# A change to a kernel

A Trainium2 kernel in raw Bass. Each change is traced through the code before it is run; then its result is given, and at the end why.

## The kernel

This version passes the check below. Parts that the changes do not touch are left out, as marked.

~~~python
import math
from contextlib import ExitStack
import concourse.bass as bass
from concourse import mybir
def build(nc, x, cond, l1_wx, l1_wh, l1_b, w_theta, w_phi, w_g,
          l2_wx, l2_wh, l2_b, f_w1, f_b1, f_w2, f_b2, out):
    f32 = mybir.dt.float32
    bf16 = mybir.dt.bfloat16
    f16 = mybir.dt.float16
    ALU = mybir.AluOpType
    ACT = mybir.ActivationFunctionType
    NB, T, D = x.shape
    H = D
    LAT = w_theta.shape[0]
    P = 128
    CH = P // NB
    NCH = T // CH
    ITER = NCH // 2
# ... lines 19 to 28 stand in the diff
    i32 = mybir.dt.int32
    EXPONENT = 0x7F800000
    ctx = ExitStack()
    with ctx:
        def sb(name, shape, dt=f32):
            return ctx.enter_context(nc.sbuf_tensor(name, shape, dt))
        def ps(name):
            return ctx.enter_context(nc.psum_tensor(name, [P, 512], f32))
        def sem(name):
            return ctx.enter_context(nc.semaphore(name))
        x_rows = sb("x_rows", [P, 2, D])
        xT = sb("xT", [P, NCH + 1, P])
        x2T = sb("x2T", [P, NCH + 1, P])
        xin = sb("xin", [P, 2, P])
        xres = sb("xres", [P, 2, P])
        ident = sb("ident", [P, P])
        ones = sb("ones", [P, P])
        wx = [sb(f"wx{n}", [P, 4 * H]) for n in (1, 2)]
        wh = [sb(f"wh{n}", [P, 4 * H]) for n in (1, 2)]
        bias = [sb(f"bias{n}", [P, 4 * H]) for n in (1, 2)]
        cond_rows = sb("cond_rows", [NB, H])
        h0 = sb("h0", [P, NB])
# ... lines 51 to 56 left out
        units = sb("units", [P, 2])
        exponent = sb("exponent", [P, 1], i32)
# ... lines 59 to 65 stand in the diff
        wtp = sb("wtp", [P, 2, D])
        wg_rows = sb("wg_rows", [P, D])
        proj = sb("proj", [P, 2, D])
        w1 = sb("w1", [P, NJ * P])
        w2 = sb("w2", [P, NJ, D])
        b1 = sb("b1", [P, NJ])
# ... lines 72 to 78 stand in the diff
        warm_w = sb("warm_w", [P, P], bf16)
        warm_x = sb("warm_x", [P, 512], bf16)
        zeros = sb("zeros", [P, 2 * P], bf16)
        ring = sb("ring", [P, STEPS, NB])
        hist = sb("hist", [P, 2, P])
        hist_late = sb("hist_late", [P, NB, T - STEPS])
        rows = sb("rows", [P, 2, 2 * D])
        rows_t = sb("rows_t", [P, NB, 2 * D])
# ... lines 87 to 89 left out
        batch_of = sb("batch_of", [NB, P])
        same_batch = sb("same_batch", [P, 2 * P])
        scores = sb("scores", [P, 2 * P])
# ... lines 93 to 107 stand in the diff
        rows_loaded = [sem("rows_loaded0"), sem("rows_loaded1")]
        x_transposed = sem("x_transposed")
        xT_kept = sem("xT_kept")
        cond_transposed = sem("cond_transposed")
        wtp_cleared = sem("wtp_cleared")
        bias1_cleared = sem("bias1_cleared")
# ... lines 114 to 123 stand in the diff
        bias2_cleared = sem("bias2_cleared")
        set2_ready = sem("set2_ready")
# ... lines 126 to 132 stand in the diff
        h_inputs = [sem("h_inputs1"), sem("h_inputs2")]
        scale_made = [sem("scale_made1"), sem("scale_made2")]
# ... lines 135 to 138 left out
        o_done = [sem("o_done1"), sem("o_done2")]
        c_ready = [sem("c_ready1"), sem("c_ready2")]
        h_ready = [sem("h_ready1"), sem("h_ready2")]
        hi_ready = [sem("hi_ready1"), sem("hi_ready2")]
# ... lines 143 to 151 stand in the diff
        outer_ready = sem("outer_ready")
        p_kept = sem("p_kept")
# ... lines 154 to 166 left out
        x2_projected = sem("x2_projected")
# ... lines 168 to 174 left out
        def gate_cols(g):
            return slice(g * H, (g + 1) * H)
        x_ctb = x.rearrange("b (c t) d -> c t b d", t=CH)
        out_tb = out.rearrange("b (c t) d -> c t b d", t=CH)
        def h_unit(layer):
            return scale[layer][:, 0:1]
        def w_unit(layer):
            return scale[layer][:, 1:2]
        def h_back(layer):
            return scale[layer][:, 2:3]
        def pair_back(layer):
            return scale[layer][:, 3:4]
        def part(layer, which, g):
            return wh_parts[layer][:, which, gate_cols(g)]
        def rest_of_first(g):
            nc.vector.scalar_tensor_tensor(out=part(0, 1, g), in0=wh[0][:, gate_cols(g)], scalar=w_unit(0),
                                           in1=part(0, 0, g), op0=ALU.mult, op1=ALU.subtract
# ... lines 192 to 198 stand in the diff
        def _(sp):
            sp.dma_start(x_rows[:, 0, :], x_ctb[0]).then_inc(rows_loaded[0], 16)
            sp.dma_start(cond_rows[:], cond).then_inc(cond_loaded, 16)
            sp.wait_ge(bias1_cleared, 1)
            sp.dma_start(bias[0][0:1, :], l1_b.unsqueeze(0)).then_inc(bias1_loaded, 16)
# ... lines 204 to 206 left out
            def move_rows(c, slot):
                sp.wait_ge(rows_kept, c + 3 + (c == NCH - 1))
                sp.dma_start(rows_t[c * CH:(c + 1) * CH, :, :], rows[:, slot, :]).then_inc(rows_moved[slot], 16)
            for c in range(NCH):
                if c < NCH - 1:
                    sp.wait_ge(x_transposed, c + 1)
                    sp.dma_start(x_rows[:, c % 2, :], x_ctb[min(c + 2, NCH - 1)]).then_inc(rows_loaded[c % 2], 16)
# ... lines 214 to 221 left out
            sp.wait_ge(x2_done, NB // 2)
            def bring(i, half):
                c = i * 2 + half
                sp.wait_ge(y_ready, c)
                sp.dma_start(xres[:, half:half + 1, :], x2T[:, bass.ds(c, 1), :]).then_inc(xres_loaded[half], 16)
                sp.wait_ge(x2_projected, c)
                sp.dma_start(xin[:, 1 - half:2 - half, :], x2T[:, bass.ds(c + 1, 1), :]
                             ).then_inc(xin_loaded[1 - half], 16)
            def store(c, slot, count):
                sp.wait_ge(y_copied, count + 1)
                sp.dma_start(out_tb[c], y_sb[:, slot, :]).then_inc(y_stored[slot], 16)
            sp.dma_start(xres[:, 1, :], x2T[:, 1, :]).then_inc(xres_loaded[1], 16)
# ... lines 234 to 246 left out
            for slot in range(2):
                sp.wait_ge(y_stored[slot], 16 * (NCH // 2 + 1 + slot))
        @block.gpsimd
        def _(pool):
# ... lines 251 to 259 left out
            nc.gpsimd.memset(bias[1][:], 0.0).then_inc(bias2_cleared, 1)
            pool.wait_ge(bias2_cleared, 1)
            pool.dma_start(bias[1][0:1, :], l2_b.unsqueeze(0)).then_inc(weights2_loaded, 16)
            pool.dma_start(wx[1][:], l2_wx).then_inc(weights2_loaded, 16)
            pool.dma_start(wh[1][:], l2_wh).then_inc(wh2_loaded, 16)
            pool.dma_start(w1[:], f_w1).then_inc(weights2_loaded, 16)
            pool.dma_start(w2[:], f_w2.rearrange("(j p) d -> p j d", p=P)).then_inc(weights2_loaded, 16)
            pool.dma_start(b1[:], f_b1.rearrange("(j p) -> p j", p=P),
                           allow_slow_non_contiguous=True).then_inc(weights2_loaded, 16)
# ... lines 269 to 296 stand in the diff
                    nc.tensor.matmul(bank[:, :], warm_w[:], warm_x[:], start=True, stop=True)
            def initial(layer, g):
                return nc.tensor.matmul(step_out(0, 0, g), wh[layer][:, gate_cols(g)], h0[:], start=False,
                                        stop=True, skip_group_check=True)
            def add_zeros(n, layer, count):
                pe.wait_ge(o_done[layer], count)
                for _ in range(n):
                    nc.tensor.matmul(bankV[:, :], zeros[:, 0:P], warm_x[:], start=False, stop=True,
                                     skip_group_check=True)
# ... lines 306 to 333 stand in the diff
            pe.wait_ge(ident_ready, 2)
            pe.wait_ge(rows_loaded[0], 16)
# ... lines 336 to 356 stand in the diff
            project_gate(0, 0, GO, xT[:, 0, :]).then_inc(o_ready[0], 1)
            bias_gate(0, 0, GF)
            project_gate(0, 0, GF, xT[:, 0, :]).then_inc(f_ready[0], 1)
# ... lines 360 to 367 left out
            def row_products(half, bank):
                nc.tensor.matmul(bank[:, 0:2 * D], ring[:, CH * half:CH * half + CH, :].rearrange("p t b -> p (t b)"),
# ... lines 370 to 373 left out
            def early_attention(values, c0, q0, n):
                return nc.tensor.matmul(bankV[:, q0:q0 + n], values, scores[:, c0:c0 + n],
                                        start=False, stop=True, skip_group_check=True)
            def rhs(i, p):
                return xT[:, bass.ds(i * 2 + (p + 1), 1), :].rearrange("p c n -> p (c n)")
            def beside1(i, s, first=False, last=False):
                p, t = s // CH, s % CH
                if t == 0:
                    pe.wait_ge(rows_loaded[1 - p], i * 16 + 16 * (p + 1))
                    nc.tensor.transpose(bankU[:, 0:P], x_rows[:, 1 - p, :], ident[:]).then_inc(x_transposed, 1)
                if s == 2 and first:
                    pe.wait_ge(rows_kept, 1)
                    pe.sem_inc(rows_ready, 1)
# ... lines 387 to 398 stand in the diff
                                     ).then_inc(queries_ready, 1)
                if t == 4:
                    pe.wait_ge(queries_kept, i * 2 + (p + 1))
                    pe.wait_ge(rows_kept, i * 2 + (p + 2))
                    score_products(0, ring[:, CH * (1 - p):CH * (2 - p), :].rearrange("p t b -> p (t b)"), 0, 2 * P
# ... lines 404 to 449 stand in the diff
            score_products(0, last_keys, 0, P).then_inc(scores_ready, 1)
# ... lines 451 to 466 stand in the diff
            pe.wait_ge(parts_ready[1], PARTS[1])
            def outer_pair(q):
                if q >= 1:
                    pe.wait_ge(p_kept, q)
                for k in range(2):
                    last = nc.tensor.matmul(bankU[:, P * k:P * k + P],
                                            rows_t[:, 2 * q + k, 0:D], rows_t[:, 2 * q + k, D:2 * D],
                                            start=True, stop=True)
                last.then_inc(outer_ready, 1)
            LATE = T - STEPS
            def attend_pair(q):
# ... lines 478 to 480 left out
                for k in range(2):
                    last = nc.tensor.matmul(bankY[:, LATE * k:LATE * k + LATE],
                                            p_batch[:, 2 * q + k, :],
                                            hist_late[:, 2 * q + k, :], start=True, stop=True)
                last.then_inc(late_attn_ready, 1)
            def ffn_up(half, j, bank=bankU):
                return nc.tensor.matmul(bank[:, P * j:P * j + P],
                                        w1[:, j * P:j * P + P],
                                        ring[:, CH * half:CH * half + CH, :].rearrange("p t b -> p (t b)"),
# ... lines 490 to 494 left out
            for s in range(STEPS):
# ... lines 496 to 502 stand in the diff
                    score_products(0, last_keys, P, P)
                    score_products(P, hist[:, 0, :], P, P).then_inc(scores_ready, 1)
                if s == 1:
                    pe.wait_ge(rows0_kept, 1)
                    pe.wait_ge(scores_kept, NCH + 2)
                    keep_warm(bankY, 2)
                    pe.wait_ge(o_done[1], 2)
                    early_attention(rows[:, 0, D:2 * D], 0, P, P)
                    early_attention(rows0[:], P, P, P).then_inc(early_attn_ready, 1)
                if s == 2:
                    pe.wait_ge(rows_moved[1], 16 * (ITER + 1))
# ... lines 514 to 530 stand in the diff
                    for j in (2 * s - 20, 2 * s - 19):
                        last = ffn_up(0, j)
                    if s == 11:
                        last.then_inc(hidden_ready, 2)
# ... lines 535 to 545 stand in the diff
                    pe.wait_ge(relu_done, 4 + 2)
# ... lines 547 to 553 left out
                    add_zeros(1, 1, s + 1)
# ... lines 555 to 561 stand in the diff
                        keep_warm(bankY, 2)
                        for j in range(2):
                            ffn_up(1 - p, j)
                    if t == 1:
                        for j in range(2, 4):
                            last = ffn_up(1 - p, j)
                        last.then_inc(hidden_ready, 1)
# ... lines 569 to 576 left out
                    if t == 5:
                        pe.wait_ge(relu_done, c * 4 + 4)
                        ffn_down(2)
# ... lines 580 to 593 stand in the diff
            pe.wait_ge(y_copied, NCH + 1)
            residual(xres[:, 1, :])
            pe.wait_ge(hi_ready[1], T)
            for j in range(NJ):
                ffn_up(1, j, UP_BANKS[j]).then_inc(hidden_ready, 1)
            for j in range(NJ):
                if j % 2 == 0:
                    pe.wait_ge(relu_done, 4 * NCH + 1 + j // 2)
                else:
                    pe.wait_ge(relu_act_done, 1 + j // 2)
                last = ffn_down(j)
            last.then_inc(y_ready, 1)
        @block.scalar
        def _(act):
            act.dma_start(wh[0][:], l1_wh).then_inc(wh1_loaded, 16)
            act.dma_start(wx[0][:], l1_wx).then_inc(wx1_loaded, 16)
# ... lines 610 to 612 left out
            nc.scalar.mul(xT[:, 0, :], bankU[:, 0:P], Z_UNIT).then_inc(xT_kept, 1)
            act.wait_ge(cond_transposed, 1)
            nc.scalar.mul(h0[:], bankY[:, 0:NB], Z_UNIT).then_inc(h0_kept, 1)
            def high_parts(layer):
                nc.scalar.mul(wh_parts[layer][:, 0, :], wh[layer][:], w_unit(layer)).then_inc(parts_ready[layer], 1)
            def keep_proj(k):
                if k == 0:
                    act.wait_ge(proj_ready, 1)
                    act.wait_ge(scale_made[0], SCALED)
                    nc.scalar.mul(proj[:, 0, :], bankY[:, 0:P], pair_back(0))
                    nc.scalar.mul(proj[:, 1, :], bankY[:, P:2 * P], h_back(0))
                else:
                    nc.scalar.mul(proj_at[:], bankY[:, 2 * P:3 * P], pair_back(0)).then_inc(rows_kept, 1)
# ... lines 626 to 641 stand in the diff
                if s == 14:
                    nc.scalar.mul(whf[1][:], wh[1][:, gate_cols(GF)], w_unit(1)).then_inc(parts_ready[1], 1)
                if s == 15:
                    nc.scalar.mul(w1[:], w1[:], h_back(1)).then_inc(set2_ready, 1)
            def step(layer, s, n, first=False, opening=False):
                p, t = s // CH, s % CH
                n1 = n + 1
                if opening:
                    act.sem_inc(f_done[layer], 1)
                else:
                    act.wait_ge(f_ready[layer], n1)
# ... lines 653 to 688 stand in the diff
                    nc.scalar.mul(xT[:, bass.ds(c, 1), :].rearrange("p c n -> p (c n)"),
                                  bankU[:, 0:P], Z_UNIT).then_inc(xT_kept, 1)
                if t == 2 and s == 2 and first:
                    act.wait_ge(rows_cleared, 1)
                    nc.scalar.copy(same_batch[:].rearrange("p (c n) -> p c n", c=2),
                                   bankY[:, 3 * P:4 * P].unsqueeze(1).broadcast_to([P, 2, P])).then_inc(rows_kept, 1)
                elif t == 2:
                    keep_rows(p, i, i * 2 + p)
                if t == 3:
                    act.wait_ge(queries_ready, i * 2 + (p + 1))
                    nc.scalar.copy(queries[:], bankU[:, 0:2 * P]).then_inc(queries_kept, 1)
            for s in range(STEPS):
                step(0, s, s, first=s == 0, opening=s == 0)
# ... lines 702 to 709 left out
            for s in range(STEPS):
                step(0, s, (ITER - 1) * STEPS + s)
                beside1(ITER - 1, s, last=s >= CH)
            act.wait_ge(rows_moved[0], ITER * 16 + 16)
            act.wait_ge(rows_ready, NCH + 1)
            nc.scalar.copy(rows[:, 0, D:2 * D], bankU[:, D:2 * D]).then_inc(rows_kept, 1)
            act.wait_ge(rows_ready, NCH + 2)
            nc.scalar.copy(rows[:, 0, 0:D], fbank[1][:, 0:D]).then_inc(rows_kept, 1)
            for s in range(STEPS):
                step(1, s, s, opening=s == 0)
                if s == 0:
# ... lines 721 to 727 stand in the diff
                    nc.scalar.copy(p_batch[:, 2 * q:2 * q + 2, :].rearrange("p a n -> p (a n)"),
                                   bankU[:, 0:2 * D]).then_inc(p_kept, 1)
            with act.Fori(1, ITER) as i:
# ... lines 731 to 737 stand in the diff
                                     bias=b1[:, j:j + 1]).then_inc(relu_act_done, 1)
        @block.vector
        def _(dve):
            nc.vector.memset(warm_w[:], 1.0)
            nc.vector.memset(warm_x[:], 1.0).then_inc(consts_ready, 1)
            nc.vector.memset(bias[0][:], 0.0).then_inc(bias1_cleared, 1)
            nc.vector.memset(ones[:], Z_UNIT)
            nc.vector.memset(zeros[:], 0.0).then_inc(consts_ready, 1)
            nc.vector.memset(ring[:, CH:STEPS, :], 0.0).then_inc(ring_cleared, 1)
# ... lines 747 to 749 left out
            nc.vector.memset(exponent[:], EXPONENT).then_inc(units_set, 1)
# ... lines 751 to 760 stand in the diff
                                        apply_absolute_value=True).then_inc(scale_made[layer], 1)
            def spread_most(layer, made):
                dve.wait_ge(scale_made[layer], made)
                nc.vector.tensor_scalar(w_diag[:], ident[:], w_most[layer][:], 1.0 / Z_UNIT, ALU.mult,
                                        ALU.mult).then_inc(scale_made[layer], 1)
            def top_of(layer, top):
                dve.wait_ge(top_ready[layer], 1)
                nc.vector.tensor_reduce(w_top[:], top, axis=mybir.AxisListType.X, op=ALU.max
                                        ).then_inc(scale_made[layer], 1)
            def power_of(layer, made):
                dve.wait_ge(scale_made[layer], made)
                nc.vector.tensor_tensor(out=w_pow[:].bitcast(i32), in0=w_top[:].bitcast(i32), in1=exponent[:],
                                        op=ALU.bitwise_and).then_inc(scale_made[layer], 1)
                dve.wait_ge(scale_made[layer], made + 1)
                nc.vector.tensor_scalar(w_pow[:], w_pow[:], W_LOW, W_HIGH, ALU.max, ALU.min
                                        ).then_inc(scale_made[layer], 1)
            def inverse_of(layer, made):
                dve.wait_ge(scale_made[layer], made)
                nc.vector.tensor_tensor(out=w_inv[:].bitcast(i32), in0=w_pow[:].bitcast(i32), in1=exponent[:],
                                        op=ALU.bitwise_xor).then_inc(scale_made[layer], 1)
            def units_of(layer, made):
                nc.vector.tensor_scalar(scale[layer][:, 0:1], w_pow[:], 2.0 ** 5 / W_LOW, None,
                                        ALU.mult).then_inc(scale_made[layer], 1)
                dve.wait_ge(scale_made[layer], made)
                nc.vector.tensor_scalar(scale[layer][:, 1:3], units[:], w_inv[:], None,
                                        ALU.mult).then_inc(scale_made[layer], 1)
            def fills_of(layer, made):
                dve.wait_ge(scale_made[layer], made)
                nc.vector.tensor_scalar(unit_fill[layer][:], ones[:, 0:NB], h_unit(layer), 1.0 / Z_UNIT,
                                        ALU.mult, ALU.mult).then_inc(scale_made[layer], 1)
# ... lines 791 to 807 stand in the diff
            fills_of(0, 8)
# ... lines 809 to 815 stand in the diff
                if not opening:
# ... lines 817 to 823 stand in the diff
                    rest_of_first(GI)
                dve.wait_ge(o_done[layer], n1)
                nc.vector.tensor_tensor(out=ogate_h[:], in0=ogate[:], in1=unit_fill[layer][:],
                                        op=ALU.mult).then_inc(h_inputs[layer], 1)
                dve.wait_ge(h_inputs[layer], n * 2 + 2)
                nc.vector.tensor_tensor(out=ring[:, s, :], in0=tanhc, in1=ogate_h[:],
                                        op=ALU.mult).then_inc(h_ready[layer], 1)
                nc.vector.tensor_tensor(out=h_hi[:, s, :], in0=tanhc, in1=ogate_h[:],
                                        op=ALU.mult).then_inc(hi_ready[layer], 1)
                dve.wait_ge(hi_ready[layer], n1)
                nc.vector.tensor_tensor(out=h_lo[:, s, :], in0=ring[:, s, :], in1=h_hi[:, s, :],
                                        op=ALU.subtract).then_inc(lo_ready[layer], 1)
                if first:
                    rest_of_first(GO)
            def keep_scores(n):
                nc.vector.tensor_tensor(out=scores[:, 0:n], in0=bankY[:, 2 * P:2 * P + n], in1=same_batch[:, 0:n],
                                        op=ALU.mult).then_inc(scores_kept, 1)
# ... lines 841 to 861 left out
            for s in range(STEPS):
# ... lines 863 to 868 left out
                if s == 3:
                    dve.wait_ge(scale_made[1], 2)
                    nc.vector.tensor_reduce(w_most[1][:], w_halves[:], axis=mybir.AxisListType.X, op=ALU.max
                                            ).then_inc(scale_made[1], 1)
# ... lines 873 to 891 left out
            dve.wait_ge(scores_ready, NCH + 1)
            keep_scores(P)
            dve.wait_ge(lo_ready[0], T)
            nc.vector.memset(fc_slots, 0.0).then_inc(scan_inputs[1], 1)
            early_x2(0)
            dve.wait_ge(scale_made[1], SCALED + 2)
            def late_x2(q):
                dve.wait_ge(late_attn_ready, q + 1)
                nc.vector.scalar_tensor_tensor(out=late(x2T)[:, 2 * q:2 * q + 2],
# ... lines 901 to 903 left out
                                               op0=ALU.mult, op1=ALU.add).then_inc(x2_done, 1)
# ... lines 905 to 973 left out
~~~

## The check

Each version is built for the chip and then run in the instruction-level simulator with its race detector on. The run must end, and the outputs must be finite and agree with the reference within bounds. A version can fail by a data race, a semaphore race, a deadlock, NaN or inf, wrong values, a read of memory that it has not written, or a refusal by the build. The simulator fills memory that was never written with NaN and refuses most reads of bytes that still belong to an earlier tile.

## Change 1, to the kernel above

~~~diff
--- before.py
+++ after.py
@@ -19,10 +19,9 @@
     STEPS = 2 * CH
     NJ = f_w1.shape[1] // P
     WARM1 = [0, 0, 0, 0, 1, 3, 1, 3]
-    WARM2 = [0, 2, 1, 2, 2, 2, 2, 3]
+    WARM2 = [0, 2, 1, 1, 2, 2, 1, 1]
     GI, GF, GO, GG = range(4)
-    GATES = [GF, GG, GI, GO]
-    GINNER = [GG, GI]
+    SEEDED = [GG, GI, GO]
     SC_OUT = 1.0 / math.sqrt(D)
     Z_UNIT = 2.0 ** 10
     W_LOW, W_HIGH = 2.0 ** 8, 2.0 ** 18
@@ -59,7 +58,7 @@
         scale = [sb(f"scale{n}", [P, 4]) for n in (1, 2)]
         unit_fill = [sb(f"unit_fill{n}", [P, NB]) for n in (1, 2)]
         ogate_h = sb("ogate_h", [P, NB])
-        o_bias = [sb(f"o_bias{n}", [P, P]) for n in (1, 2)]
+        seeds = [sb(f"seeds{n}", [P, 3, P]) for n in (1, 2)]
         wh_parts = [sb(f"wh_parts{n}", [P, 2, 4 * H], f16) for n in (1, 2)]
         wh_rest = sb("wh_rest", [P, 4 * H])
         whf = [sb(f"whf{n}", [P, H]) for n in (1, 2)]
@@ -72,7 +71,7 @@
         b2 = sb("b2", [P, D])
         fgate = sb("fgate", [P, NB])
         ogate = sb("ogate", [P, NB])
-        scan = sb("scan", [P, 98])
+        scan = sb("scan", [P, 4 * NB])
         h_hi = sb("h_hi", [P, STEPS, NB], f16)
         h_lo = sb("h_lo", [P, STEPS, NB], f16)
         warm = sb("warm", [P, 1])
@@ -93,15 +92,19 @@
         p_batch = sb("p_batch", [P, NB, D])
         relu = sb("relu", [P, NJ, P])
         y_sb = sb("y_sb", [P, 2, D])
-        gibank = [ps("gibank0"), ps("gibank1")]
         fbank = [ps("fbank0"), ps("fbank1")]
-        cell = ps("cell")
+        gbank, ibank, cell = ps("gbank"), ps("ibank"), ps("cell")
         bankU, bankV, bankY = ps("bankU"), ps("bankV"), ps("bankY")
-        c_scan, tanhc = cell[:, 0:3 * NB], cell[:, 3 * NB:4 * NB]
-        c_psum = c_scan.rearrange("p (b k) -> p b k", k=3)[:, :, 2]
-        scan_mul, scan_add = scan[:, 0:3 * NB], scan[:, 3 * NB + 1:6 * NB + 1]
-        gi_slots = scan[:, 2:6 * NB + 2].rearrange("p (g b k) -> p g b k", g=2, k=3)[:, :, :, 0]
-        fc_slots = scan_add.rearrange("p (b k) -> p b k", k=3)[:, :, 2]
+        c_scan, tanhc = cell[:, 0:2 * NB], cell[:, 2 * NB:3 * NB]
+        c_psum = c_scan.rearrange("p (b k) -> p b k", k=2)[:, :, 1]
+        scan_mul, scan_add = scan[:, 0:2 * NB], scan[:, 2 * NB:4 * NB]
+        g_slots = scan_mul.rearrange("p (b k) -> p b k", k=2)[:, :, 1]
+        i_slots = scan_add.rearrange("p (b k) -> p b k", k=2)[:, :, 0]
+        fc_slots = scan_add.rearrange("p (b k) -> p b k", k=2)[:, :, 1]
+        def shared_cols(p, g):
+            if g == GO:
+                return bankV[:, (2 + p) * P:(3 + p) * P]
+            return (gbank if g == GG else ibank)[:, p * P:(p + 1) * P]
         ident_ready = sem("ident_ready")
         weights2_loaded = sem("weights2_loaded")
         cond_loaded = sem("cond_loaded")
@@ -114,10 +117,6 @@
         attn_w_loaded = sem("attn_w_loaded")
         proj_ready = sem("proj_ready")
         consts_ready = sem("consts_ready")
-        scan_set = sem("scan_set")
-        wx_ready = sem("wx_ready")
-        wh_ready = sem("wh_ready")
-        bias_ready = sem("bias_ready")
         wx1_loaded = sem("wx1_loaded")
         wh1_loaded = sem("wh1_loaded")
         bias1_loaded = sem("bias1_loaded")
@@ -126,7 +125,8 @@
         h0_kept = sem("h0_kept")
         rows_kept = sem("rows_kept")
         f_ready = [sem("f_ready1"), sem("f_ready2")]
-        gi_ready = [sem("gi_ready1"), sem("gi_ready2")]
+        g_ready = [sem("g_ready1"), sem("g_ready2")]
+        i_ready = [sem("i_ready1"), sem("i_ready2")]
         o_ready = [sem("o_ready1"), sem("o_ready2")]
         f_done = [sem("f_done1"), sem("f_done2")]
         scan_inputs = [sem("scan_inputs1"), sem("scan_inputs2")]
@@ -143,9 +143,9 @@
         lo_ready = [sem("lo_ready1"), sem("lo_ready2")]
         parts_ready = [sem("parts_ready1"), sem("parts_ready2")]
         hist_done = sem("hist_done")
-        o_bias_ready = sem("o_bias_ready")
-        o_bias_kept = sem("o_bias_kept")
-        o_seeded = sem("o_seeded")
+        bias_spread = sem("bias_spread")
+        seeds2_kept = sem("seeds2_kept")
+        seeded = sem("seeded")
         rows_ready = sem("rows_ready")
         rows_cleared = sem("rows_cleared")
         rows_moved = [sem("rows_moved0"), sem("rows_moved1")]
@@ -192,7 +192,7 @@
                                            ).then_inc(parts_ready[0], 1)
         PARTS = [2 + 3, 3 + 2]
         SCALED = 10
-        SET2 = 1 + 2 + 1 + 1 + 1
+        SET2 = 1 + 2 + 1
         def at(eng, value):
             return value if isinstance(value, int) else eng.snap(value)
         @block.sync
@@ -269,28 +269,18 @@
             pool.dma_start(b2[:], f_b2.unsqueeze(0).broadcast_to([P, D])).then_inc(weights2_loaded, 16)
             nc.gpsimd.memset(x2T[:, NCH, :], 0.0).then_inc(set2_ready, 1)
             nc.gpsimd.memset(rows[:, 0, :], 0.0).then_inc(rows_cleared, 1)
-        UP_BANKS = [bankU, cell, gibank[0], fbank[0]]
+        UP_BANKS = [bankU, cell, gbank, fbank[0]]
         @block.tensor
         def _(pe):
             def gate_out(p, g):
-                if g == GF:
-                    return fbank[p][:, 0:P]
-                if g == GO:
-                    return bankV[:, (2 + p) * P:(3 + p) * P]
-                return gibank[p][:, 0:2 * P].rearrange("p (t g b) -> p t g b", g=2, b=NB)[:, :, GINNER.index(g), :]
+                return fbank[p][:, 0:P] if g == GF else shared_cols(p, g)
             def step_out(p, t, g):
-                if g in (GF, GO):
-                    return gate_out(p, g)[:, NB * t:NB * t + NB]
-                c0 = (2 * t + GINNER.index(g)) * NB
-                return gibank[p][:, c0:c0 + NB]
-            def moving(tile, g):
-                return tile if g in (GF, GO) else tile.rearrange("p (t b) -> p t b", b=NB)
-            def bias_gate(layer, p, g):
-                return nc.tensor.matmul(gate_out(p, g), bias[layer][:, gate_cols(g)],
-                                        moving(ones[:, :], g),
-                                        start=g in (GF, GG), stop=False, skip_group_check=True)
+                return gate_out(p, g)[:, NB * t:NB * t + NB]
+            def bias_gate(layer, p, g, start=False):
+                return nc.tensor.matmul(gate_out(p, g), bias[layer][:, gate_cols(g)], ones[:],
+                                        start=start or g == GF, stop=False, skip_group_check=True)
             def project_gate(layer, p, g, tile):
-                return nc.tensor.matmul(gate_out(p, g), wx[layer][:, gate_cols(g)], moving(tile, g),
+                return nc.tensor.matmul(gate_out(p, g), wx[layer][:, gate_cols(g)], tile,
                                         start=False, stop=False, skip_group_check=True)
             def keep_warm(bank, n):
                 for _ in range(n):
@@ -306,28 +296,30 @@
             def top_product(layer, out, made=2):
                 pe.wait_ge(scale_made[layer], made)
                 nc.tensor.matmul(out, ones[:], w_diag[:], start=True, stop=True).then_inc(top_ready[layer], 1)
-            def step(layer, s, count, o_parts=None, seeded=None):
+            def step(layer, s, count, o_parts=None, after_seeds=None):
                 p, t = s // CH, s % CH
-                def passes(h, gs):
-                    for g in gs:
-                        for part in range(2):
-                            last = nc.tensor.matmul(step_out(p, t, g), wh_parts[layer][:, part, gate_cols(g)],
-                                                    h[:, (s - 1) % STEPS, :],
-                                                    start=False, stop=True, skip_group_check=True)
+                def passes(h, g, parts):
+                    for part in parts:
+                        last = nc.tensor.matmul(step_out(p, t, g), wh_parts[layer][:, part, gate_cols(g)],
+                                                h[:, (s - 1) % STEPS, :],
+                                                start=False, stop=True, skip_group_check=True)
                     return last
                 pe.wait_ge(h_ready[layer], count)
                 nc.tensor.matmul(step_out(p, t, GF), whf[layer][:], ring[:, (s - 1) % STEPS, :],
                                  start=False, stop=True, skip_group_check=True).then_inc(f_ready[layer], 1)
+                if after_seeds is not None:
+                    pe.wait_ge(seeded, after_seeds)
                 pe.wait_ge(hi_ready[layer], count)
-                passes(h_hi, [GG, GI])
+                passes(h_hi, GG, (0, 1))
+                passes(h_hi, GI, (0,))
                 pe.wait_ge(lo_ready[layer], count)
-                passes(h_lo, [GG, GI]).then_inc(gi_ready[layer], 1)
+                passes(h_lo, GG, (0, 1)).then_inc(g_ready[layer], 1)
+                passes(h_hi, GI, (1,))
+                passes(h_lo, GI, (0, 1)).then_inc(i_ready[layer], 1)
                 if o_parts:
                     pe.wait_ge(parts_ready[layer], o_parts)
-                if seeded is not None:
-                    pe.wait_ge(o_seeded, seeded)
-                passes(h_hi, [GO])
-                passes(h_lo, [GO]).then_inc(o_ready[layer], 1)
+                passes(h_hi, GO, (0, 1))
+                passes(h_lo, GO, (0, 1)).then_inc(o_ready[layer], 1)
             first_two = hist[:, 0:2, :].rearrange("p c n -> p (c n)")
             pe.wait_ge(consts_ready, 1)
             keep_warm(bankV, 6)
@@ -336,21 +328,19 @@
             nc.tensor.transpose(bankU[:, 0:P], x_rows[:, 0, :], ident[:]).then_inc(x_transposed, 1)
             pe.wait_ge(cond_loaded, 16)
             nc.tensor.transpose(bankY[:, 0:NB], cond_rows[:], ident[0:NB, 0:NB]).then_inc(cond_transposed, 1)
-            pe.wait_ge(bias_ready, 1)
-            bias_gate(0, 0, GG)
+            pe.wait_ge(consts_ready, 2)
+            pe.wait_ge(bias1_loaded, 16)
+            bias_gate(0, 0, GG, start=True)
             pe.wait_ge(wh1_loaded, 16)
             pe.wait_ge(h0_kept, 1)
-            bias_gate(0, 0, GI)
+            bias_gate(0, 0, GI, start=True)
             initial(0, GI)
-            top_product(0, gibank[1][:, 0:P])
-            pe.wait_ge(wh_ready, 1)
+            top_product(0, fbank[1][:, 0:P])
             initial(0, GG)
             pe.wait_ge(xT_kept, 1)
             pe.wait_ge(wx1_loaded, 16)
-            project_gate(0, 0, GI, xT[:, 0, :])
-            pe.wait_ge(wx_ready, 1)
-            project_gate(0, 0, GG, xT[:, 0, :]).then_inc(gi_ready[0], 1)
-            pe.wait_ge(consts_ready, 2)
+            project_gate(0, 0, GG, xT[:, 0, :]).then_inc(g_ready[0], 1)
+            project_gate(0, 0, GI, xT[:, 0, :]).then_inc(i_ready[0], 1)
             nc.tensor.matmul(bankV[:, :], zeros[:, 0:P], warm_x[:], start=True, stop=True, skip_group_check=True)
             bias_gate(0, 0, GO)
             initial(0, GO)
@@ -387,12 +377,14 @@
                 if t == 0 and not (first and s == 0):
                     pe.wait_ge(rows_kept, i * 2 + (p + 1))
                     row_products(1 - p, bankY)
-                if t in (0, 1):
-                    for g in (GATES[0:1], GATES[1:3])[t]:
-                        bias_gate(int(last), 1 - p, g)
+                if t == 0:
+                    if first and s == 0:
+                        pe.wait_ge(scale_made[0], 3)
+                    bias_gate(int(last), 1 - p, GF)
                 if s == 1 and first:
                     pe.wait_ge(o_done[0], 2)
-                    bias_gate(0, 1, GO).then_inc(o_bias_ready, 1)
+                    for g in SEEDED:
+                        bias_gate(0, 1, g).then_inc(bias_spread, 1)
                 if t == 2:
                     pe.wait_ge(xT_kept, i * 2 + (p + 2))
                     nc.tensor.matmul(bankU[:, 0:2 * P], proj_at[:], first_two, start=True, stop=True
@@ -404,46 +396,46 @@
                                    ).then_inc(scores_ready, 1)
                 if t == 2 and not last:
                     project_gate(0, 1 - p, GF, rhs(i, p))
-                if t == 3:
-                    for g in GATES[1:]:
-                        if g == GO:
-                            pe.wait_ge(o_seeded, i * 2 + (p + 1))
-                            pe.wait_ge(o_done[0], i * STEPS + (s + 1))
+                if s == 5 and first:
+                    pe.wait_ge(scale_made[1], 5)
+                keep_warm(bankU, WARM1[t])
+                if t in (3, 4):
+                    for g in (SEEDED[0:2], SEEDED[2:3])[t - 3]:
+                        pe.wait_ge(seeded, i * 2 + (p + 1))
+                        pe.wait_ge(o_done[0], i * STEPS + (s + 1))
                         if last:
                             initial(1, g)
                         else:
                             project_gate(0, 1 - p, g, rhs(i, p))
-                if s == 5 and first:
-                    pe.wait_ge(scale_made[1], 5)
-                keep_warm(bankU, WARM1[t])
                 if t == 6:
                     pe.wait_ge(scores_kept, i * 2 + (p + 1))
                     pe.wait_ge(o_done[0], i * STEPS + (s + 1))
                     early_attention(rows[:, p, D:2 * D], 0, 0, 2 * P)
-                elif t not in (0, 3) and not (first and s == 1):
+                elif t not in (0, 3, 4) and not (first and s == 1):
                     add_zeros(1 + (t == 1), 0, i * STEPS + (s + 1))
             for s in range(STEPS):
                 if s == 1:
                     pe.wait_ge(parts_ready[0], 4)
                 if s > 0:
-                    step(0, s, s, o_parts=PARTS[0] if s == 1 else None, seeded={2: 1, CH + 1: 2}.get(s))
+                    step(0, s, s, o_parts=PARTS[0] if s == 1 else None, after_seeds={2: 1, CH + 1: 2}.get(s))
                 if s == 8:
-                    pe.wait_ge(o_bias_kept, 1)
+                    pe.wait_ge(seeds2_kept, 1)
                 beside1(0, s, first=True)
                 if s == 4:
                     top_product(1, bankU[:, 2 * P:3 * P], 4)
                 if s == 7:
                     pe.wait_ge(weights2_loaded, 96)
-                    nc.tensor.matmul(bankU[:, 0:P], bias[1][:, gate_cols(GO)], ones[:], start=True, stop=True
-                                     ).then_inc(o_bias_ready, 1)
+                    for k, g in enumerate(SEEDED):
+                        nc.tensor.matmul(bankU[:, k * P:(k + 1) * P], bias[1][:, gate_cols(g)], ones[:],
+                                         start=True, stop=True).then_inc(bias_spread, 1)
             with pe.Fori(1, ITER - 1) as i:
                 for s in range(STEPS):
-                    step(0, s, i * STEPS + s, seeded=i * 2 + (s // CH + 1) if s % CH == 1 else None)
+                    step(0, s, i * STEPS + s, after_seeds=i * 2 + (s // CH + 1) if s % CH == 1 else None)
                     beside1(i, s)
             for s in range(STEPS):
                 if s == CH:
                     pe.wait_ge(set2_ready, SET2)
-                step(0, s, (ITER - 1) * STEPS + s, seeded=NCH - 1 + s // CH if s % CH == 1 else None)
+                step(0, s, (ITER - 1) * STEPS + s, after_seeds=NCH - 1 + s // CH if s % CH == 1 else None)
                 beside1(ITER - 1, s, last=s >= CH)
             last_keys = ring[:, CH:STEPS, :].rearrange("p t b -> p (t b)")
             pe.wait_ge(h_ready[0], T)
@@ -451,16 +443,14 @@
             nc.tensor.matmul(bankU[:, D:2 * D], last_keys, proj[:, 1, :], start=True, stop=True
                              ).then_inc(rows_ready, 1)
             nc.tensor.matmul(fbank[1][:, 0:D], last_keys, proj[:, 0, :], start=True, stop=True).then_inc(rows_ready, 1)
-            for g in GINNER:
-                bias_gate(1, 1, g)
             pe.wait_ge(scores_kept, NCH + 1)
             pe.wait_ge(rows_kept, NCH + 2)
             early_attention(rows[:, 0, D:2 * D], 0, 0, P).then_inc(early_attn_ready, 1)
             pe.wait_ge(rows_kept, NCH + 3)
             bias_gate(1, 1, GF)
             pe.wait_ge(x2_first, 1)
-            project_gate(1, 0, GG, x2T[:, 0, :])
-            project_gate(1, 0, GI, x2T[:, 0, :]).then_inc(gi_ready[1], 1)
+            project_gate(1, 0, GG, x2T[:, 0, :]).then_inc(g_ready[1], 1)
+            project_gate(1, 0, GI, x2T[:, 0, :]).then_inc(i_ready[1], 1)
             project_gate(1, 0, GO, x2T[:, 0, :]).then_inc(o_ready[1], 1)
             project_gate(1, 0, GF, x2T[:, 0, :]).then_inc(f_ready[1], 1)
             pe.sem_inc(x2_projected, 1)
@@ -496,7 +486,7 @@
                 if s == 2:
                     pe.wait_ge(x2_first, 2)
                 if s > 0:
-                    step(1, s, s, seeded={4: NCH + 1, 12: NCH + 2}.get(s))
+                    step(1, s, s, after_seeds={4: NCH + 1, 12: NCH + 2}.get(s))
                 if s == 0:
                     nc.tensor.matmul(bankU[:, 0:D], hist[:, 0, :], proj[:, 1, :], start=True, stop=True
                                      ).then_inc(rows0_ready, 1)
@@ -514,17 +504,18 @@
                     pe.wait_ge(rows_moved[0], 16 * (ITER + 2))
                 if 2 <= s < 2 + NB // 2:
                     outer_pair(s - 2)
-                if s in (2, 3):
-                    for g in (GATES[0:1], GATES[1:3])[s - 2]:
-                        project_gate(1, 1, g, x2T[:, 1, :])
+                if s == 2:
+                    project_gate(1, 1, GF, x2T[:, 1, :])
                 if 4 <= s < 4 + NB // 2:
                     attend_pair(s - 4)
-                if s == 4:
-                    pe.wait_ge(o_seeded, NCH + 1)
-                    pe.wait_ge(o_done[1], 5)
-                    project_gate(1, 1, GO, x2T[:, 1, :]).then_inc(x2_projected, 1)
-                if s in (8, 9, 12):
-                    bias_gate(1, 0, {8: GF, 9: GG, 12: GI}[s])
+                if s in (4, 5, 6):
+                    pe.wait_ge(seeded, NCH + 1)
+                    pe.wait_ge(o_done[1], s + 1)
+                    last = project_gate(1, 1, SEEDED[s - 4], x2T[:, 1, :])
+                    if s == 6:
+                        last.then_inc(x2_projected, 1)
+                if s == 8:
+                    bias_gate(1, 0, GF)
                 if s in (10, 11):
                     if s == 10:
                         pe.wait_ge(p_kept, NB // 2)
@@ -535,11 +526,12 @@
                 if s == 12:
                     pe.wait_ge(x2_done, NB // 2)
                     project_gate(1, 0, GF, x2T[:, 2, :])
+                    pe.wait_ge(seeded, NCH + 2)
+                    pe.wait_ge(o_done[1], 13)
                     project_gate(1, 0, GG, x2T[:, 2, :])
                 if s == 13:
+                    pe.wait_ge(o_done[1], 14)
                     project_gate(1, 0, GI, x2T[:, 2, :])
-                    pe.wait_ge(o_seeded, NCH + 2)
-                    pe.wait_ge(o_done[1], 14)
                     project_gate(1, 0, GO, x2T[:, 2, :]).then_inc(x2_projected, 1)
                 if s == 14:
                     residual(x2T[:, 0, :])
@@ -555,7 +547,7 @@
             with pe.Fori(1, ITER) as i:
                 for s in range(STEPS):
                     p, t = s // CH, s % CH
-                    step(1, s, i * STEPS + s, seeded=i * 2 + (p + NCH + 1) if t == 1 else None)
+                    step(1, s, i * STEPS + s, after_seeds=i * 2 + (p + NCH + 1) if t == 1 else None)
                     c = i * 2 + p
                     if t == 0:
                         pe.wait_ge(y_copied, c + 1)
@@ -580,14 +572,15 @@
                         ffn_down(3).then_inc(y_ready, 1)
                     if t == 2:
                         pe.wait_ge(xin_loaded[1 - p], i * 16 + 16)
-                    if t in (2, 3, 6):
-                        g = {2: GF, 3: GG, 6: GI}[t]
-                        bias_gate(1, 1 - p, g)
-                        project_gate(1, 1 - p, g, xin[:, 1 - p, :])
-                    if t == 7:
-                        pe.wait_ge(o_seeded, c + (NCH + 1))
+                    if t == 2:
+                        bias_gate(1, 1 - p, GF)
+                        project_gate(1, 1 - p, GF, xin[:, 1 - p, :])
+                    if t in (3, 6, 7):
+                        pe.wait_ge(seeded, c + (NCH + 1))
                         pe.wait_ge(o_done[1], i * STEPS + (s + 1))
-                        project_gate(1, 1 - p, GO, xin[:, 1 - p, :]).then_inc(x2_projected, 1)
+                        last = project_gate(1, 1 - p, {3: GG, 6: GI, 7: GO}[t], xin[:, 1 - p, :])
+                        if t == 7:
+                            last.then_inc(x2_projected, 1)
                     if WARM2[t]:
                         add_zeros(WARM2[t], 1, i * STEPS + (s + 1))
             pe.wait_ge(xres_loaded[1], 16 * (ITER + 1))
@@ -626,16 +619,11 @@
             def set_layer2(s):
                 if s == 4:
                     act.wait_ge(weights2_loaded, 96)
-                    nc.scalar.mul(wx[1][:, 0:3 * H], wx[1][:, 0:3 * H], Z_UNIT).then_inc(set2_ready, 1)
+                    nc.scalar.mul(wx[1][:, 0:2 * H], wx[1][:, 0:2 * H], Z_UNIT).then_inc(set2_ready, 1)
                 if s == 5:
-                    nc.scalar.mul(wx[1][:, gate_cols(GG)], wx[1][:, gate_cols(GG)], 2.0 * Z_UNIT).then_inc(set2_ready, 1)
-                    nc.scalar.mul(bias[1][:, gate_cols(GG)], bias[1][:, gate_cols(GG)], 2.0).then_inc(set2_ready, 1)
-                if s == 6:
-                    act.wait_ge(scale_made[1], 2)
-                    nc.scalar.mul(wh[1][:, gate_cols(GG)], wh[1][:, gate_cols(GG)], 2.0).then_inc(set2_ready, 1)
+                    nc.scalar.mul(wx[1][:, 2 * H:4 * H], wx[1][:, 2 * H:4 * H], Z_UNIT).then_inc(set2_ready, 1)
                 if s == 12:
                     act.wait_ge(scale_made[1], SCALED + 2)
-                    act.wait_ge(set2_ready, SET2 - 1)
                     high_parts(1)
                 if s == 13:
                     nc.scalar.mul(wh_rest[:], wh[1][:], w_unit(1)).then_inc(parts_ready[1], 1)
@@ -653,36 +641,42 @@
                     nc.scalar.activation(fgate[:], fbank[p][:, NB * t:NB * t + NB],
                                          ACT.Sigmoid, scale=1.0 / Z_UNIT).then_inc(f_done[layer], 1)
                 if first:
-                    act.wait_ge(wh_ready, 1)
                     act.wait_ge(scale_made[0], SCALED - 2)
                     high_parts(0)
-                act.wait_ge(gi_ready[layer], n1)
-                nc.scalar.activation(gi_slots,
-                                     gibank[p][:, 2 * NB * t:2 * NB * (t + 1)].rearrange("p (g b) -> p g b", g=2),
-                                     ACT.Tanh, scale=0.5 / Z_UNIT).then_inc(scan_inputs[layer], 1)
+                act.wait_ge(g_ready[layer], n1)
+                nc.scalar.activation(g_slots, shared_cols(p, GG)[:, NB * t:NB * t + NB],
+                                     ACT.Tanh, scale=1.0 / Z_UNIT).then_inc(scan_inputs[layer], 1)
+                act.wait_ge(i_ready[layer], n1)
+                nc.scalar.activation(i_slots, shared_cols(p, GI)[:, NB * t:NB * t + NB],
+                                     ACT.Sigmoid, scale=1.0 / Z_UNIT).then_inc(scan_inputs[layer], 1)
                 act.wait_ge(o_ready[layer], n1)
-                nc.scalar.activation(ogate[:], bankV[:, (2 + p) * P + NB * t:(2 + p) * P + NB * t + NB],
+                nc.scalar.activation(ogate[:], shared_cols(p, GO)[:, NB * t:NB * t + NB],
                                      ACT.Sigmoid, scale=1.0 / Z_UNIT).then_inc(o_done[layer], 1)
                 act.wait_ge(c_ready[layer], n1)
-                nc.scalar.activation(tanhc, c_psum, ACT.Tanh,
-                                     scale=0.5).then_inc(h_inputs[layer], 1)
+                nc.scalar.activation(tanhc, c_psum, ACT.Tanh).then_inc(h_inputs[layer], 1)
             def keep_rows(slot, i, c, bank=bankY):
                 act.wait_ge(rows_moved[slot], i * 16 + 16)
                 act.wait_ge(rows_ready, c + 1)
                 nc.scalar.copy(rows[:, slot, :], bank[:, 0:2 * D]).then_inc(rows_kept, 1)
-            def keep_bias(layer, out):
-                act.wait_ge(o_bias_ready, layer + 1)
-                nc.scalar.copy(o_bias[layer][:], out).then_inc((o_seeded, o_bias_kept)[layer], 1)
-            def seed_o(layer, p):
-                nc.scalar.copy(bankV[:, (3 - p) * P:(4 - p) * P], o_bias[layer][:]).then_inc(o_seeded, 1)
+            def keep_seeds(k):
+                act.wait_ge(bias_spread, k + 1)
+                return nc.scalar.copy(seeds[0][:, k, :], shared_cols(1, SEEDED[k]))
+            def seed(layer, p):
+                for k, g in enumerate(SEEDED):
+                    last = nc.scalar.copy(shared_cols(1 - p, g), seeds[layer][:, k, :])
+                last.then_inc(seeded, 1)
             def beside1(i, s, first=False, last=False):
                 p, t = s // CH, s % CH
                 if first and s == 1:
-                    keep_bias(0, bankV[:, 3 * P:4 * P])
+                    for k in range(3):
+                        last_kept = keep_seeds(k)
+                    last_kept.then_inc(seeded, 1)
                 if first and s == 7:
-                    keep_bias(1, bankU[:, 0:P])
+                    act.wait_ge(bias_spread, 6)
+                    nc.scalar.copy(seeds[1][:].rearrange("p k n -> p (k n)"), bankU[:, 0:3 * P]
+                                   ).then_inc(seeds2_kept, 1)
                 if t == 0 and not (first and s == 0):
-                    seed_o(int(last), p)
+                    seed(int(last), p)
                 if t == 1:
                     c = at(act, i * 2 + (p + 1))
                     act.wait_ge(x_transposed, i * 2 + (p + 2))
@@ -721,7 +715,7 @@
                     act.wait_ge(rows0_ready, 1)
                     nc.scalar.copy(rows0[:], bankU[:, 0:D]).then_inc(rows0_kept, 1)
                 if s in (3, 11):
-                    seed_o(1, s // CH)
+                    seed(1, s // CH)
                 if 2 <= s < 2 + NB // 2:
                     q = s - 2
                     act.wait_ge(outer_ready, q + 1)
@@ -731,7 +725,7 @@
                 for s in range(STEPS):
                     step(1, s, i * STEPS + s)
                     if s % CH == 0:
-                        seed_o(1, s // CH)
+                        seed(1, s // CH)
             for j in (1, 3):
                 act.wait_ge(hidden_ready, NCH + 1 + j)
                 nc.scalar.activation(relu[:, j, :], UP_BANKS[j][:, P * j:P * j + P], ACT.Relu,
@@ -751,10 +745,7 @@
             dve.wait_ge(ident_ready, 2)
             nc.vector.tensor_copy(batch_of[:].rearrange("p (t b) -> p t b", b=NB),
                                   ident[0:NB, 0:NB].unsqueeze(1).broadcast_to([NB, CH, NB])).then_inc(batch_ready, 1)
-            nc.vector.memset(scan[:], 1.0).then_inc(scan_set, 1)
-            dve.wait_ge(scan_set, 1)
-            nc.vector.memset(scan_mul.rearrange("p (b k) -> p b k", k=3)[:, :, 0], 0.0).then_inc(scan_set, 1)
-            nc.vector.memset(fc_slots, 0.0).then_inc(scan_inputs[0], 1)
+            nc.vector.memset(scan[:], 0.0).then_inc(scan_inputs[0], 1)
             def most_of(out, cols, layer, loaded):
                 dve.wait_ge(loaded, 16)
                 nc.vector.tensor_reduce(out, wh[layer][:, cols], axis=mybir.AxisListType.X, op=ALU.max,
@@ -791,17 +782,9 @@
                 nc.vector.tensor_scalar(scale[layer][:, 3:4], h_back(layer), h_back(layer), SC_OUT,
                                         ALU.mult, ALU.mult).then_inc(scale_made[layer], 1)
             dve.wait_ge(units_set, 3)
-            dve.wait_ge(bias1_loaded, 16)
-            nc.vector.tensor_scalar(bias[0][:, gate_cols(GG)], bias[0][:, gate_cols(GG)], 2.0, None,
-                                    ALU.mult).then_inc(bias_ready, 1)
             most_of(w_most[0][:], slice(0, 4 * H), 0, wh1_loaded)
             spread_most(0, 1)
-            nc.vector.tensor_scalar(wh[0][:, gate_cols(GG)], wh[0][:, gate_cols(GG)], 2.0, None,
-                                    ALU.mult).then_inc(wh_ready, 1)
-            dve.wait_ge(wx1_loaded, 16)
-            nc.vector.tensor_scalar(wx[0][:, gate_cols(GG)], wx[0][:, gate_cols(GG)], 2.0, None,
-                                    ALU.mult).then_inc(wx_ready, 1)
-            top_of(0, gibank[1][:, 0:P])
+            top_of(0, fbank[1][:, 0:P])
             power_of(0, 3)
             inverse_of(0, 5)
             units_of(0, 6)
@@ -809,7 +792,6 @@
             nc.vector.tensor_scalar(whf[0][:], wh[0][:, gate_cols(GF)], w_unit(0), None,
                                     ALU.mult).then_inc(parts_ready[0], 1)
             dve.wait_ge(parts_ready[0], 2)
-            dve.wait_ge(wh_ready, 1)
             rest_of_first(GG)
             def step(layer, s, n, first=False, opening=False):
                 n1 = n + 1
@@ -817,7 +799,7 @@
                     dve.wait_ge(f_done[layer], n1)
                     nc.vector.tensor_tensor(out=fc_slots, in0=fgate[:], in1=c_psum,
                                             op=ALU.mult).then_inc(scan_inputs[layer], 1)
-                dve.wait_ge(scan_inputs[layer], n * 2 + 2)
+                dve.wait_ge(scan_inputs[layer], n * 3 + 3)
                 nc.vector.tensor_tensor_scan(out=c_scan, data0=scan_mul, data1=scan_add, initial=0.0,
                                              op0=ALU.mult, op1=ALU.add).then_inc(c_ready[layer], 1)
                 if first:
~~~

### Trace

**Step 1. Inventory, in diff order.**
- Constants: WARM2 is lowered; GATES and GINNER become SEEDED = [GG, GI, GO].
- SBUF: `seeds` (two of [P,3,P]) replaces `o_bias`; `scan` goes from 98 to 4*NB columns.
- PSUM: `gibank` x2 becomes `gbank` and `ibank`. The scan views use k=2. `shared_cols` is new.
- Semaphores: scan_set, wx_ready, wh_ready and bias_ready go. gi_ready splits into g_ready and i_ready. bias_spread, seeds2_kept and seeded replace the o_* trio. SET2 is 4.
- PE: new gate outputs and pass order; the prologue puts the top product in `fbank[1]`; beside1 spreads biases at s=1 and projects at t=3,4; layer 1's first trip spreads biases at s=7; layer 2 projects at s=4,5,6,12,13 and loop t=3,6,7.
- ACT: layer-2 doubling is removed, g and i are separate activations, and `seed` writes three regions.
- DVE: one scan memset, no doubling, wait `n * 3 + 3`.

**Step 2. Shapes and space.** The `s in (3, 11)` steps and scan 98 = 6*16+2 give NB=16, CH=8, STEPS=16. The banks are fbank x2, gbank, ibank, cell, U, V, Y: eight of eight. `shared_cols` uses columns 0:128 and 128:256 of gbank and ibank, and 256:512 of bankV; all fit in 512. SBUF grows by 2048-136 bytes per partition; NCH is not printed, so no total can be formed.

**Step 3. Scan arithmetic.** Is c still f*c + i*g? Per batch, element 0 has mul 0 and add i, so the state is i. Element 1 has mul g and add f*c, giving g*i + f*c, which is what `c_psum` (k index 1) reads. No later write touches mul slot 0, and the memset leaves it 0. The old state was 2c with tanh scale 0.5; now the state is c and the tanh scale is 1. Doubling is gone from wh, wx and bias of both layers together. The layer-2 wx scaling covers 0:2H and 2H:4H once each. The values agree.

**Step 4. Does the scan memset precede ACT's first `g_slots` write?** The old chain ran through wx_ready. In the first step ACT runs `act.wait_ge(scale_made[0], SCALED - 2)` before the g activation. The eighth increment comes from DVE, in queue order after the memset, so the pair stays ordered.

**Step 5. scan_inputs.** Step 0: memset 1, g 2, i 3; the wait is 3. Step 1: fc, g, i give 6; the wait is 6. Layer 2 opens with the fc memset, again 3. ACT cannot add the next step's g early, since it waits on c_ready and then on g_ready, which follows h_hi. i_slots and fc_slots are different elements of `scan_add`.

**Step 6. Prologue.** Bias matmuls read `ones`, whose memset precedes the zeros memset that raises consts_ready to 2; PE waits for 2 and for bias1_loaded 16. GG and GI now lie in separate banks, each with start=True. wh1_loaded, h0_kept, xT_kept and wx1_loaded are still awaited, and nobody rewrites wh, wx or bias of layer 1, so for these tensors the dropped waits guard nothing.
The top product now sits in fbank[1]. Could the first `bias_gate(..., GF)` with start=True overwrite it while DVE reads? scale_made[0] is 1 (most), 2 (spread), 3 (top_of); PE waits for 3 at s=0. That closes it, and DVE needs only top_ready, so there is no cycle.

**Step 7. has_written.** The Trainium skill's PSUM page says that start clears the whole bank on the written quadrants, and a matmul without it overwrites where the bit is clear. `bias_gate(0,0,GG,start=True)` clears gbank and sets columns 0:128. At s=1 the half-1 bias matmul has start=False, finds clear bits, overwrites and sets them. ACT seeds leave the bits alone, so later projections add to the seed. The next start in gbank is the tail's ffn_up. bankV bits were set by the zeros matmul.

**Step 8. Collisions in the shared gbank and ibank.** Both halves now share a bank, so any PE write beside an ACT read is a fault. In a step, g_ready follows the last GG pass; after it PE writes only ibank, then bankV after i_ready. ACT reads gbank, then ibank, then bankV, always behind those. The next GG pass waits for hi_ready, which needs o_done.
Side work: s=1 waits for `o_done[0], 2`; t=3 and t=4 wait for `seeded` and o_done at s+1. In layer 2, s=4,5,6 wait for o_done s+1, s=12 for 13, s=13 for 14, and loop t=3,6,7 for s+1. All are guarded.

**Step 9. ACT seeding against PE.** Count of seeded: s=1 makes 1, s=8 makes 2, middle (i,p) makes 2i+p+1, the last layer-1 block NCH. `after_seeds` is 1 at s=2, 2 at s=9, 2i+p+1 at t=1, and NCH-1 or NCH in the final trip: equal. Layer 2: s=3 gives NCH+1, awaited at step 4; s=11 gives NCH+2, awaited at step 12; i=1,p=0 gives NCH+3, and 2+0+NCH+1 matches.
While ACT seeds, PE's printed work at t=0 uses bankY, bankU and fbank, WARM2[0] is 0, and beside1 skips add_zeros at t=0. The next step's first matmul goes to fbank before the seeded wait. The condition around `add_zeros(1, 1, s + 1)` in layer 2's first trip is left out.

**Step 10. Seed capture.** bias_spread reaches 1,2,3 at s=1; ACT copies gbank while PE may write ibank, different banks. add_zeros is skipped at `first and s == 1`, and step 2 waits for seeded 1. At s=7 three products go to bankU 0:384 after weights2_loaded 96. DVE's read of columns 2P:3P ended by scale_made[1] = 5, awaited at s=5 before keep_warm. ACT waits for bias_spread 6; PE waits for seeds2_kept before beside1 at s=8 touches bankU. Three starts in one bank hurt nothing, as none accumulates.

**Step 11. Layer-2 preparation.** set2_ready: pool 1, ACT s=4, s=5, s=15, total 4 = SET2. The removed SET2-1 wait protected a rewrite of wh[1] that no longer exists; high_parts(1) still waits for SCALED+2. `initial(1, g)` comes after the SET2 wait, which transitively covers the wh[1] load. In the last half block seeds[1] fills half 0, then initial and project add to it; GF still takes its bias by matmul.

**Step 12. Layer-2 projections.** Half 1 is seeded at s=3, projected by s=6 and used at s=8. Half 0 is seeded at s=11, projected at s=12 and 13 and used at the loop's first step. In the loop, xin is awaited at t=2 and projection ends at t=7 with x2_projected. The later increment at s=6 delays only readers of that count; SP's `bring` needs count c, and the projections at s=4 to 6 add waits only for ACT's `seeded` and o_done, so no cycle shows.

**Step 13. Forecast.** No printed access stays unordered and no count disagrees. The riskiest new access is ACT's seeding of the other half of gbank and ibank; it is closed by `pe.wait_ge(seeded, after_seeds)` before the GG passes and by o_ready before ACT's seed. The version is expected to pass; the left-out lines are the remaining risk.

Verdict before the run: it passes the check (chance of passing: 86 in 100).

### Result

The version passed the check. It also gave the right result on a Trainium2 chip.

## Why change 1 passed

A near version failed with a data race:

~~~text
RaceCondition: Single-core race (core 0)
READ(ones) without proper synchronization with prior op WRITE(ones) which is DVE instruction #4, but this READ is only synchronized with DVE instructions through #3.
Prior Instruction I-3171 : DVE Memset out=[dt.float32@ones_set:[[128, 128], [1, 128]]] mode=Const constant=1149239296 
Current Instruction I-228 :  PE Matmult wait:S[bias1_loaded]>=16 out=[dt.float32@gbank_set:[[512, 128], [1, 128]]] in=[dt.float32@ones_set:[[128, 128], [1, 128]], dt.float32@bias1_set+384:[[512, 128], [1, 128]]] start_tensor_calc=True stop_tensor_calc=False tile_size=(128, 128) tile_position=(0, 0) 
~~~

From that version to this one:

~~~diff
--- before.py
+++ after.py
@@ -20,5 +20,5 @@
     NJ = f_w1.shape[1] // P
     WARM1 = [0, 0, 0, 0, 1, 3, 1, 3]
-    WARM2 = [0, 2, 1, 2, 2, 2, 2, 3]
+    WARM2 = [0, 2, 1, 1, 2, 2, 1, 1]
     GI, GF, GO, GG = range(4)
     SEEDED = [GG, GI, GO]
@@ -329,4 +329,5 @@
             pe.wait_ge(cond_loaded, 16)
             nc.tensor.transpose(bankY[:, 0:NB], cond_rows[:], ident[0:NB, 0:NB]).then_inc(cond_transposed, 1)
+            pe.wait_ge(consts_ready, 2)
             pe.wait_ge(bias1_loaded, 16)
             bias_gate(0, 0, GG, start=True)
@@ -341,5 +342,4 @@
             project_gate(0, 0, GG, xT[:, 0, :]).then_inc(g_ready[0], 1)
             project_gate(0, 0, GI, xT[:, 0, :]).then_inc(i_ready[0], 1)
-            pe.wait_ge(consts_ready, 2)
             nc.tensor.matmul(bankV[:, :], zeros[:, 0:P], warm_x[:], start=True, stop=True, skip_group_check=True)
             bias_gate(0, 0, GO)
@@ -397,4 +397,6 @@
                 if t == 2 and not last:
                     project_gate(0, 1 - p, GF, rhs(i, p))
+                if s == 5 and first:
+                    pe.wait_ge(scale_made[1], 5)
                 keep_warm(bankU, WARM1[t])
                 if t in (3, 4):
@@ -406,11 +408,9 @@
                         else:
                             project_gate(0, 1 - p, g, rhs(i, p))
-                if s == 5 and first:
-                    pe.wait_ge(scale_made[1], 5)
                 if t == 6:
                     pe.wait_ge(scores_kept, i * 2 + (p + 1))
                     pe.wait_ge(o_done[0], i * STEPS + (s + 1))
                     early_attention(rows[:, p, D:2 * D], 0, 0, 2 * P)
-                elif t not in (0, 3) and not (first and s == 1):
+                elif t not in (0, 3, 4) and not (first and s == 1):
                     add_zeros(1 + (t == 1), 0, i * STEPS + (s + 1))
             for s in range(STEPS):
~~~

`bias_gate` reads `ones`, and PE's first read of it is the GG bias matmul, before and after the change; the change drops the `pe.wait_ge(bias_ready, 1)` that stood before it. In the kernel before the change DVE raised `bias_ready` behind the `ones` memset, so that wait protected the read. Now `pe.wait_ge(consts_ready, 2)` stands before the matmul.

DVE's opening order is `warm_w`, `warm_x`, `bias[0]`, `ones`, `zeros`; the `zeros` memset brings `consts_ready` to 2.

The near version had this wait only after the GG and GI projections. There `bias1_loaded` proved only `bias1_cleared`, DVE instruction #3. Its message names that gap: matmul I-228, waiting on `bias1_loaded`, reads `ones` while the memset I-3171, instruction #4, is unordered. Its constant 1149239296 is 1024.0, the `Z_UNIT` fill. The message and code give the rule: a wait covers only what its increment follows. Moving the wait up closes the pair; the other edits were not run separately.

The new bank sharing also holds: side projections into `gbank` and `ibank` wait for `seeded` and `o_done`, and `after_seeds` precedes the GG passes.

The trace in hindsight. The forecast was right. Step 6 decided it: it tied the `ones` read to `consts_ready` at 2, raised by the memset after `ones`, which is the exact pair of the near version's message. Recounted: scan waits 3 and 6, `SET2` 4, `seeded` 2i+p+1 in a middle trip, 2048-136 bytes of growth. Step 9 left open the condition around `add_zeros(1, 1, s + 1)`, which is not printed; the pass settles it for the simulator, and the chip run gave the right result.

To carry over. When a change removes a semaphore that an engine waited on, list every buffer whose write it also ordered by queue position, such as a constant filled earlier on that queue. Then find the wait that now precedes the first read of each.
